# A change to a kernel

A Trainium2 kernel in raw Bass. Each change is traced through the code before it is run; then its result is given, and at the end why.

## The inputs

From the reference program:

~~~python
kernel_name = 'mk_xattn_ffn_d1_seqx_r8_2634f3'
~~~

The reference program's inputs, by name, type and shape:

~~~text
x: float32 [32, 56, 256]
ctx_2048: float32 [32, 1500, 256]
mask_BxS2_bf1: bool [32, 1500]
L0_xattn_Wq: float32 [256, 256]
L0_xattn_Wk: float32 [256, 64]
L0_xattn_Wv: float32 [256, 64]
L0_xattn_Wo: float32 [256, 256]
L0_ffn_gate_w: float32 [256, 32]
L0_ffn_wg: float32 [32, 256, 96]
L0_ffn_wu: float32 [32, 256, 96]
L0_ffn_wd: float32 [32, 96, 256]
L0_ffn_sg: float32 [256, 192]
L0_ffn_su: float32 [256, 192]
L0_ffn_sd: float32 [192, 256]
~~~

## The kernel

This version passes the check below. Parts that the changes do not touch are left out, as marked.

~~~python
from contextlib import ExitStack
import numpy as np
import concourse.bass as bass
from concourse import mybir
F32 = mybir.dt.float32
BF16 = mybir.dt.bfloat16
U8 = mybir.dt.uint8
F32R = mybir.dt.float32r
ALU = mybir.AluOpType
ACT = mybir.ActivationFunctionType
AX_X = mybir.AxisListType.X
B, NQ, D = 32, 56, 256
NK = 1500
G, J, DH = 4, 4, 16
H = G * J
T = B * NQ
NT = T // 128
BLK = 448
NBLK = T // BLK
E, TOPK, FE, FS = 32, 6, 96, 192
HID = E * FE + FS
NH = -(-HID // 128)
HP = NH * 128
EPS = 1e-5
THIRD = [(0, 512), (512, 512), (1024, NK - 1024)]
CHUNK = [(c, min(128, NK - c)) for c in range(0, NK, 128)]
NC = len(CHUNK)
QH = H * NQ
TQ = 2 * NQ
NU = 3 * 2 * G
# ... lines 31 to 51 left out
    last = sum(cost[w[0]] for w in work) - UNITS_END
    order, done, n = [], 0, 0
# ... lines 54 to 63 left out
UNITS_BEGIN, UNITS_END, UNITS_BURST = 80, 330, 2
KV_STEPS = (2, 6, 10)
ORDER = batch_order()
QBANDS = [0, 0, 0, 1, 1, 2]
NBAND = len(QBANDS)
BANDS = NBAND * DH
EXTRA = BANDS
MASKROW = EXTRA + 12
ROWS = MASKROW + 1
MASKED = -2.0 ** 100
VSTEPS = [1, 2, 4]
UP = list(range(16, 32)) * 2
CREDIT = 2
def _dram_in(nc, name, shape, dt):
    return nc.dram_tensor(name, shape, dt, kind="ExternalInput").ap()
def build(nc, x_nat, x_tr, ctx_tr, mask, w_q, w_kv, w_o, gate_w, w_moe, c_ident, c_identb, c_krows,
          c_qrows, c_sel, out_tr):
    ctx = ExitStack()
    with ctx:
        def sb(name, shape, dt, scope=ctx):
            return scope.enter_context(nc.sbuf_tensor(name, shape, dt))
        def sem(name):
            return ctx.enter_context(nc.semaphore(name))
        ident = sb("ident", [128, 128], F32)
        identb = sb("identb", [128, 128], BF16)
        wq = sb("wq", [128, 2, D], F32)
        wkv = sb("wkv", [128, 2, 128], F32)
        wo = sb("wo", [128, J, D], F32)
        gate = sb("gate", [128, 2, E], F32)
        resid = sb("resid", [128, 2, T], F32)
        attn = sb("attn", [128, J, T], F32)
        stats = sb("stats", [128, NT, 6], F32)
        mv = sb("mv", [128, NT, 2], F32)
        var = sb("var", [128, NT], F32)
        std = sb("std", [128, NT], F32)
        rstd = sb("rstd", [128, NT], F32)
        newt = sb("newt", [128, NT], F32)
        warm = sb("warm", [1, 2], F32)
        att = ExitStack()
        qst = sb("qst", [ROWS, H, T], BF16, att)
# ... lines 104 to 123 left out
        xnat = attn_flat[:, 0:NT * D].rearrange("p (n d) -> p n d", d=D)
        xnT = attn_flat[:, NT * D:NT * D + 2 * T].rearrange("p (h t) -> p h t", h=2)
# ... lines 126 to 128 left out
        att.close()
        wmoe = sb("wmoe", [128, NH, 6, 128], F32)
        assert NH * 6 * 128 * 4 <= H * T * 2 + 2 * 2 * NK * 4
        x1nat, x2T = xnat, xnT
        score = sb("score", [128, NT, E + 2], F32)
        top8 = sb("top8", [128, NT, 8], F32)
        rest = sb("rest", [128, NT, E + 2], F32)
        chosen = sb("chosen", [128, NT, E], F32)
        wsum = sb("wsum", [128, NT], F32)
        wrec = sb("wrec", [128, NT], F32)
        cres = sb("cres", [128, NT, E], F32)
        cparts = sb("cparts", [128, NT, 3 * E], BF16)
        combine = sb("combine", [3 * E + 1, T], BF16)
        sel = sb("sel", [3 * E + 1, HP], BF16)
        silu = [sb(f"silu{p}", [128, BLK], F32) for p in range(2)]
        gated = sb("gated", [128, BLK], F32)
        hid = sb("hid", [128, BLK], F32)
        x2p = [sb(f"x2p{a}", [128, 2, T], F32R) for a in range(2)]
        hidp = [[sb(f"hidp{p}{a}", [128, BLK], F32R) for a in range(2)] for p in range(2)]
        wgup = [[sb(f"wgup{p}{a}", [128, 4, 128], F32R) for a in range(2)] for p in range(2)]
        wdp = [[sb(f"wdp{p}{a}", [128, 2, 128], F32R) for a in range(2)] for p in range(2)]
        stp = [ctx.enter_context(nc.psum_tensor(f"stp{p}", [128, 2, 512], F32)) for p in range(2)]
        sbk = [ctx.enter_context(nc.psum_tensor(f"sbk{p}", [128, 512], F32)) for p in range(2)]
        obk = ctx.enter_context(nc.psum_tensor("obk", [128, 512], F32))
        misc = ctx.enter_context(nc.psum_tensor("misc", [128, 512], F32))
        sbkb = sbk[0][:, :].bitcast(BF16)
        qbank = [stp[0][:, 0, :], stp[0][:, 1, :], stp[1][:, 0, :], stp[1][:, 1, :]]
        k_parts = nc.dram_tensor("k_parts", (2, 3, DH * G, NK), BF16, kind="Internal").ap()
        q_parts = nc.dram_tensor("q_parts", (2, 128, 3, T), BF16, kind="Internal").ap()
        mask_bias = nc.dram_tensor("mask_bias", (B, NK), BF16, kind="Internal").ap()
# ... lines 159 to 168 left out
        vec = sem("vec")
        var_done = sem("var_done")
        std_done = sem("std_done")
        xn_done = sem("xn_done")
        xt_ready = sem("xt_ready")
        xt_done = sem("xt_done")
# ... lines 175 to 198 left out
        norm_step = sem("norm_step")
        y_ready = sem("y_ready")
        res_done = sem("res_done")
        x1t_ready = sem("x1t_ready")
        x1_done = sem("x1_done")
        lg_ready = sem("lg_ready")
        score_done = sem("score_done")
        cp_done = sem("cp_done")
        ct_ready = sem("ct_ready")
        ct_done = sem("ct_done")
        sel_in = sem("sel_in")
        NWP = 4
        WP = [(n * NH // NWP, (n + 1) * NH // NWP) for n in range(NWP)]
        w_in = [sem(f"w_in{n}") for n in range(NWP)]
        gu_ready = sem("gu_ready")
        x2_high = sem("x2_high")
        x2_cut = sem("x2_cut")
        gu_cut = [sem("gu_high"), sem("gu_low")]
        d_cut = [sem("d_high"), sem("d_low")]
        silu_done = sem("silu_done")
# ... lines 219 to 223 left out
        def first_batch(part):
            part(-2, -1, 0, kv=True)
        def over_batches(eng, part):
            part(-1, -1, 1, kv=True, turn=True)
            part(-1, -1, 1, nxt=True)
            part(0, 0, 0, now=True, nxt=True, turn=True, kv=True)
            part(1, 0, 1, now=True, nxt=True, turn=True, kv=True, end=True)
            with eng.Fori(1, B // 2 - 1) as i:
                for p in range(2):
                    part(2 * i + p, i, p, now=True, nxt=True, turn=True, kv=True, end=True)
            part(B - 2, B // 2 - 1, 0, now=True, nxt=True, turn=True, end=True)
            part(B - 1, B // 2 - 1, 1, now=True, end=True)
            part(B, B // 2, 0, end=True)
        def included(now, nxt, turn, kv, end):
            has = {"st": now, "pv": now, "u": nxt, "qb": nxt, "mx": nxt, "kv": kv, "last": end, "o": end}
            return [w for w in ORDER if (turn if w == ("vt", 2) else kv if w[0] == "vt" else has[w[0]])]
        def wait_weights(eng, k):
            for n, (a, _) in enumerate(WP):
                if k == a:
                    eng.wait_ge(w_in[n], 16)
        @block.sync
        def _(sync):
            def load_kvin(p):
                sync.dma_start(kvin[p][:, :, :], ctx_tr[p].rearrange("(h p) k -> p h k", p=128)) \
                    .then_inc(kvin_in[p], 16)
            sync.dma_start(maskin, mask).then_inc(mask_in, 16)
            sync.dma_start(xnat, x_nat.rearrange("(n p) d -> p n d", p=128)).then_inc(x_in, 16)
            sync.dma_start(ident[:, :], c_ident).then_inc(wkv_in, 16)
            sync.dma_start(wkv[:, :, :], w_kv.rearrange("(h p) n -> p h n", p=128)).then_inc(wkv_in, 16)
            load_kvin(0)
# ... lines 254 to 286 left out
            def row(a, r):
                return a[bass.ds(r, 1), :]
            def load_ctx(r, n):
                sync.wait_ge(kv_ready, 3 * (r - 1))
                src = ctx_tr[bass.ds(r, 1)].rearrange("o (h p) k -> p (o h) k", p=128)
                sync.dma_start(kvin[n][:, :, :], src).then_inc(kvin_in[n], 16)
# ... lines 293 to 317 left out
        def _(pe):
            def turn(src, n, banks, ready, before, base):
                pe.wait_ge(before, base + 2 * n + 2)
                if n >= 2:
                    pe.wait_ge(xt_done, base // 2 + n - 1)
                for a in range(2):
                    for h in range(2):
                        mm = pe.transpose(banks[n % 2][:, h * 256 + a * 128:h * 256 + a * 128 + 128],
                                          src[:, 2 * n + a, h * 128:h * 128 + 128], ident[:, :])
                mm.then_inc(ready, 1)
            def scores(b, p, c):
                k0, ks = CHUNK[c]
                if c == 0:
                    pe.wait_ge(qmax_done, b + 1)
                pe.wait_ge(exp_done, NC * b + c - 1 + CREDIT)
                for g in range(G):
                    mm = pe.matmul(stp[c % 2][0:ks, g // 2, (g % 2) * 224:(g % 2) * 224 + 224],
                                   kst[p][:, g, k0:k0 + ks], qb[p][:, g * 224:g * 224 + 224], start=True, stop=True)
                mm.then_inc(st_ready, 1)
# ... lines 337 to 359 left out
            def project(b, i, p, t, h):
                k0, ks = THIRD[t]
                if h == 0:
                    if not isinstance(b, int) or b or t:
                        pe.wait_ge(v_done, 4 * b + (VSTEPS[t - 1] if t else 0))
                    if t == 0:
                        pe.wait_ge(kvin_in[p], 16 * (i + 1))
                mm = pe.matmul(misc[:, 0:ks], wkv[:, h, :], kvin[p][:, h, k0:k0 + ks], start=(h == 0), stop=(h == 1))
                if h == 1:
                    mm.then_inc(kv_ready, 1)
            def turn_v(b, p, t):
                pe.wait_ge(kv_out, 2 * (3 * b + t) + 2)
                for a in range(4):
                    ks = CHUNK[4 * t + a][1]
                    mm = pe.transpose(misc[0:ks, a * 128:a * 128 + 128],
                                      kvf[(p + t) % 2][:, a * 128:a * 128 + ks], ident[:, :])
                mm.then_inc(vt_ready, 1)
            def turn_max(b):
                pe.wait_ge(nmax_step, 5 * (b + 1))
                for q in range(2 * G):
                    mm = pe.transpose(sbkb[EXTRA:EXTRA + 3, q * TQ:q * TQ + TQ], nparts[:, q, :],
                                      identb[0:TQ, 0:TQ])
                mm.then_inc(nmaxT_ready, 1)
# ... lines 383 to 402 left out
            for n in range(NT // 2):
                turn(xnat, n, sbk, xt_ready, xn_done, 0)
            pe.wait_ge(xt_done, NT // 2)
            pe.wait_ge(wq_in, 16)
            for m in range(2):
                for t in range(NBLK):
                    if m:
                        pe.wait_ge(q_out, 2 * (NBLK * (m - 1) + t + 1))
                    for h in range(2):
                        mm = pe.matmul(qbank[t][:, 0:BLK], wq[:, h, m * 128:m * 128 + 128],
                                       xnT[:, h, bass.ds(t * BLK, BLK)], start=(h == 0), stop=(h == 1))
                    mm.then_inc(q_ready, 1)
            pe.wait_ge(q_out, 4 * NBLK)
            pe.wait_ge(small_in, 48)
            pe.wait_ge(rows_in, 48)
            over_batches(pe, part)
            for t in range(NBLK):
                pe.wait_ge(norm_step, 4 * B)
                if t >= 2:
                    pe.wait_ge(res_done, t - 1)
                for h in range(2):
                    for j in range(J):
                        mm = pe.matmul(stp[t % 2][:, h, 0:BLK], wo[:, j, h * 128:h * 128 + 128],
                                       attn[:, j, bass.ds(t * BLK, BLK)], start=(j == 0), stop=(j == J - 1))
                mm.then_inc(y_ready, 1)
            pe.wait_ge(res_done, NBLK)
            for n in range(NT // 2):
                if n >= 2:
                    pe.wait_ge(x1_done, n - 1)
                for a in range(2):
                    for h in range(2):
                        c0 = (2 * n + a) * 128
                        mm = pe.transpose(sbk[n % 2][:, a * 256 + h * 128:a * 256 + h * 128 + 128],
                                          resid[:, h, c0:c0 + 128], ident[:, :])
                mm.then_inc(x1t_ready, 1)
            pe.wait_ge(x1_done, NT // 2)
            for n in range(NT // 2):
                turn(x1nat, n, sbk, xt_ready, xn_done, NT)
            pe.wait_ge(xt_done, NT)
            for n in range(NT):
                for h in range(2):
                    mm = pe.matmul(misc[:, n * E:n * E + E], x2T[:, h, n * 128:n * 128 + 128], gate[:, h, :],
                                   start=(h == 0), stop=(h == 1))
            mm.then_inc(lg_ready, 1)
            pe.wait_ge(cp_done, 1)
            pe.wait_ge(score_done, 1)
            combT = [obk[:, :].bitcast(BF16), misc[:, :].bitcast(BF16)]
            for n in range(NT):
                mm = pe.transpose(combT[n // 8][0:3 * E, n % 8 * 128:n % 8 * 128 + 128], cparts[:, n, :], identb[:, :])
            mm.then_inc(ct_ready, 1)
            pe.wait_ge(ct_done, 2)
            pe.wait_ge(sel_in, 16)
            pe.wait_ge(x2_cut, NT // 2)
            PARTS = [(0, 0), (0, 1), (1, 0)]
            def down(s, k):
                pe.wait_ge(hid_step, 4 * s + 4)
                pe.wait_ge(d_cut[1], s + 1)
                for h in range(2):
                    for n, (a, z) in enumerate(PARTS):
                        mm = pe.matmul([obk, misc][h][:, 0:BLK], wdp[k % 2][a][:, h, :], hidp[k % 2][z][:, :],
                                       start=(k == 0 and n == 0), stop=(k == NH - 1 and n == 2))
                mm.then_inc(down_done, 1)
            def tiles(t, first):
                for k in range(NH):
                    s = NH * t + k
# ... lines 468 to 488 left out
        def _(act):
            act.wait_ge(ones_set, 1)
            for n in range(CREDIT):
                nc.scalar.activation(warm[:, n:n + 1], warm[:, n:n + 1], ACT.Exp).then_inc(exp_done, 1)
            act.wait_ge(var_done, 1)
            nc.scalar.activation(std[:, :], var[:, :], ACT.Sqrt).then_inc(std_done, 1)
            def take_v(b, p, t):
                act.wait_ge(vt_ready, 3 * b + t + 1)
                for a, z, ks in ([(0, 4, 128)] if t < 2 else [(0, 3, 128), (3, 4, CHUNK[-1][1])]):
                    nc.scalar.copy(vaug[p][0:ks, 4 * t + a:4 * t + z, :, 0:DH],
                                          misc[0:ks, :].rearrange("k (c w g d) -> k c w g d", w=2, g=G, d=DH)
                                          [:, a:z, 1]).then_inc(v_done, 1)
            def part(b, i, p, now=False, nxt=False, turn=False, kv=False, end=False):
                for w in included(now, nxt, turn, kv, end):
                    if w[0] == "st":
                        c = w[1]
                        ks = CHUNK[c][1]
                        act.wait_ge(st_ready, NC * b + c + 1)
                        nc.scalar.activation(probs[c % 2][0:ks, :].rearrange("k (a n) -> k a n", a=2),
                                             stp[c % 2][0:ks, :, 0:448], ACT.Exp).then_inc(exp_done, 1)
                    elif w[0] == "vt" and w[1] == 2:
                        take_v(b + 1, (p + 1) % 2, 2)
                    elif w[0] == "vt":
                        take_v(b + 2, p, w[1])
                    elif w[0] == "kv" and w[2] == 1:
# ... lines 514 to 523 left out
                        nc.scalar.copy(kvf[n][:, 0:ts], misc[:, 0:ts]).then_inc(kv_out, 1)
            act.wait_ge(ones_set, 4)
            first_batch(part)
            for n in range(NT // 2):
                act.wait_ge(xt_ready, n + 1)
                nc.scalar.copy(xnT[:, :, n * 256:n * 256 + 256],
                               sbk[n % 2][:, :].rearrange("p (h t) -> p h t", h=2)).then_inc(xt_done, 1)
            for k in range(2 * NBLK):
                m, t = divmod(k, NBLK)
                act.wait_ge(q_ready, k + 1)
                nc.scalar.mul(qparts[m][:, 0, t * BLK:t * BLK + BLK], qbank[t][:, 0:BLK], DH ** -0.5) \
                    .then_inc(q_out, 1)
                if k >= 2:
                    act.wait_ge(q_cut, 3 * (k - 1))
                nc.scalar.mul(qf[k % 2][:, :], qbank[t][:, 0:BLK], DH ** -0.5).then_inc(q_out, 1)
            over_batches(act, part)
            for n in range(NT // 2):
                act.wait_ge(x1t_ready, n + 1)
                nc.scalar.copy(x1nat[:, 2 * n:2 * n + 2, :],
                               sbk[n % 2][:, :].rearrange("p (a d) -> p a d", a=2)).then_inc(x1_done, 1)
            act.wait_ge(var_done, 2)
            nc.scalar.activation(std[:, :], var[:, :], ACT.Sqrt).then_inc(std_done, 1)
            for n in range(NT // 2):
                act.wait_ge(xt_ready, NT // 2 + n + 1)
                nc.scalar.copy(x2p[0][:, :, n * 256:n * 256 + 256],
                               sbk[n % 2][:, :].rearrange("p (h t) -> p h t", h=2)).then_inc(x2_high, 1)
                nc.scalar.copy(x2T[:, :, n * 256:n * 256 + 256],
                               sbk[n % 2][:, :].rearrange("p (h t) -> p h t", h=2)).then_inc(xt_done, 1)
            act.wait_ge(lg_ready, 1)
            nc.scalar.activation(score[:, :, 0:E], misc[:, 0:NT * E].rearrange("p (n e) -> p n e", e=E),
                                 ACT.Sigmoid).then_inc(score_done, 1)
            def cut_gu(k):
                nc.scalar.copy(wgup[k % 2][0][:, :, :], wmoe[:, k, 0:4, :]).then_inc(gu_cut[0], 1)
            def cut_d(k):
                nc.scalar.copy(wdp[k % 2][0][:, :, :], wmoe[:, k, 4:6, :]).then_inc(d_cut[0], 1)
            def tiles(t, first):
                for k in range(NH):
                    act.wait_ge(gu_ready, NH * t + k + 1)
                    nc.scalar.activation(silu[k % 2][:, :], stp[k % 2][:, 0, 0:BLK], ACT.Silu).then_inc(silu_done, 1)
                    if first:
                        wait_weights(act, k + 2)
                    cut_gu((k + 2) % NH)
                    if not (first and k == 0):
                        cut_d((k - 1) % NH)
            wait_weights(act, 0)
            cut_gu(0)
            cut_gu(1)
# ... lines 571 to 576 left out
        def _(pool):
# ... lines 578 to 581 left out
            def take_q(b, p):
                nc.gpsimd.tensor_tensor(qs[p][:, :].rearrange("r (h q) -> r h q", h=H), qst[:, :, bass.ds(b * NQ, NQ)],
                                        zero[:, :].unsqueeze(2).to_broadcast([ROWS, H, NQ]), ALU.add) \
                    .then_inc(qs_done, 1)
            def part(b, i, p, now=False, nxt=False, turn=False, kv=False, end=False):
                for t in range(3 if kv else 0):
# ... lines 588 to 595 left out
                    nc.gpsimd.tensor_tensor(kparts[n][:, 1, 0:ts], kvf[n][0:64, 0:ts], kparts[n][:, 0, 0:ts],
                                            ALU.subtract).then_inc(k_cut, 1)
                    pool.wait_ge(k_cut, 3 * k + 2)
                    nc.gpsimd.tensor_tensor(kparts[n][:, 2, 0:ts], kres[:, 0:ts], kparts[n][:, 1, 0:ts],
                                            ALU.subtract).then_inc(k_cut, 1)
                    if now and t == 1:
                        pool.wait_ge(st_ready, NC * b + 1)
                        pool.wait_ge(qb_done, b + 1)
                        take_q(b + 2, p)
                if nxt and not now:
                    pool.wait_ge(ones_set, 4)
                    pool.wait_ge(rows_in, 48)
                    pool.wait_ge(qst_in, 16 * 2 * NBAND)
                    take_q(0, 0)
                    take_q(1, 1)
            first_batch(part)
            over_batches(pool, part)
            for n in range(NT // 2):
                pool.wait_ge(xt_done, NT // 2 + n + 1)
                c = slice(n * 256, n * 256 + 256)
                nc.gpsimd.tensor_tensor(x2p[1][:, :, c], x2T[:, :, c], x2p[0][:, :, c], ALU.subtract) \
                    .then_inc(x2_cut, 1)
            def cut_gu(s, k):
                pool.wait_ge(gu_cut[0], s + 1)
                nc.gpsimd.tensor_tensor(wgup[k % 2][1][:, :, :], wmoe[:, k, 0:4, :], wgup[k % 2][0][:, :, :],
                                        ALU.subtract).then_inc(gu_cut[1], 1)
            def cut_d(s, k):
                pool.wait_ge(d_cut[0], s + 1)
                nc.gpsimd.tensor_tensor(wdp[k % 2][1][:, :, :], wmoe[:, k, 4:6, :], wdp[k % 2][0][:, :, :],
                                        ALU.subtract).then_inc(d_cut[1], 1)
            def tiles(t, first):
                for k in range(NH):
                    s = NH * t + k
                    if first:
                        wait_weights(pool, k + 2)
                    cut_gu(s + 2, (k + 2) % NH)
                    if not (first and k == 0):
                        cut_d(s - 1, (k - 1) % NH)
# ... lines 634 to 641 left out
        def _(dve):
            step = [0]
            def own(ins):
                ins.then_inc(vec, 1)
                step[0] += 1
                return step[0]
            dve.wait_ge(mask_in, 16)
            nc.vector.tensor_scalar(maskb, maskin, -1.0, -MASKED, ALU.add, ALU.mult) \
                .then_inc(mask_cut, 1)
            def layer_norm(x, turn):
                for n in range(NT):
                    last = own(nc.vector.bn_stats(stats[:, n, :], x[:, n, :]))
                dve.wait_ge(vec, last)
                for n in range(NT):
                    last = own(nc.vector.bn_aggr(mv[:, n, :], stats[:, n, :]))
                dve.wait_ge(vec, last)
                nc.vector.tensor_scalar(var[:, :], mv[:, :, 1], EPS, None, ALU.add).then_inc(var_done, 1)
                dve.wait_ge(std_done, turn)
                dve.wait_ge(vec, own(nc.vector.reciprocal(rstd[:, :], std[:, :])))
                dve.wait_ge(vec, own(nc.vector.tensor_tensor(newt[:, :], rstd[:, :], rstd[:, :], ALU.mult)))
                dve.wait_ge(vec, own(nc.vector.tensor_tensor(newt[:, :], newt[:, :], var[:, :], ALU.mult)))
                dve.wait_ge(vec, own(nc.vector.tensor_scalar(newt[:, :], newt[:, :], -0.5, 1.5, ALU.mult, ALU.add)))
                dve.wait_ge(vec, own(nc.vector.tensor_tensor(rstd[:, :], rstd[:, :], newt[:, :], ALU.mult)))
                for n in range(NT):
                    nc.vector.tensor_scalar(x[:, n, :], x[:, n, :], mv[:, n, 0:1], rstd[:, n:n + 1],
                                            ALU.subtract, ALU.mult).then_inc(xn_done, 1)
            dve.wait_ge(x_in, 16)
            layer_norm(xnat, 1)
            for k in range(2 * NBLK):
                m, t = divmod(k, NBLK)
                q = qparts[m][:, :, t * BLK:t * BLK + BLK]
                dve.wait_ge(q_out, 2 * (k + 1))
                nc.vector.tensor_tensor(qres[:, :], qf[k % 2][:, :], q[:, 0], ALU.subtract).then_inc(q_cut, 1)
                dve.wait_ge(q_cut, 3 * k + 1)
                nc.vector.tensor_copy(q[:, 1], qres[:, :]).then_inc(q_cut, 1)
                dve.wait_ge(q_cut, 3 * k + 2)
                nc.vector.tensor_tensor(q[:, 2], qres[:, :], q[:, 1], ALU.subtract).then_inc(q_cut, 1)
                dve.wait_ge(q_cut, 3 * k + 3)
            nc.vector.memset(nmax[:, :], 0.0).then_inc(o_done, 1)
# ... lines 681 to 699 left out
            def finish(b, n):
                if n == 0:
                    dve.wait_ge(pv_ready, b + 1)
                    nc.vector.tensor_copy(attn[:, :, bass.ds(b * NQ, NQ)],
                                          obk[:, 0:224].rearrange("p (j q) -> p j q", j=J)).then_inc(norm_step, 1)
                    nc.vector.stream_shuffle(ssum, obk[:, 0:224], UP).then_inc(o_done, 1)
                elif n < 3:
                    if n == 1:
                        dve.wait_ge(o_done, b + 2)
                    c = slice((n - 1) * 112, n * 112)
                    nc.vector.reciprocal(srec[:, c], ssum[:, c]).then_inc(norm_step, 1)
                else:
                    o = attn[:, :, bass.ds(b * NQ, NQ)]
                    dve.wait_ge(norm_step, 4 * b + 3)
                    nc.vector.tensor_tensor(o, o, srec.rearrange("p (j q) -> p j q", j=J), ALU.mult) \
                        .then_inc(norm_step, 1)
            def part(b, i, p, now=False, nxt=False, turn=False, kv=False, end=False):
                bn = b + 1
                for w in included(now, nxt, turn, kv, end):
                    if w[0] == "u":
                        t, q = divmod(w[1], 2 * G)
                        dve.wait_ge(s_ready, NU * bn + w[1] + 1)
                        nc.vector.tensor_reduce(maxp[:, q, t:t + 1], sbk[w[1] % 2][0:TQ, 0:THIRD[t][1]], AX_X,
                                                ALU.max).then_inc(max_done, 1)
                    elif w[0] == "qb":
                        dve.wait_ge(qs_done, bn + 1)
# ... lines 726 to 731 left out
                        finish(b - 1, w[1])
            over_batches(dve, part)
            dve.wait_ge(resid_in, 16)
            for t in range(NBLK):
                dve.wait_ge(y_ready, t + 1)
                r = resid[:, :, bass.ds(t * BLK, BLK)]
                nc.vector.tensor_tensor(r, r, stp[t % 2][:, :, 0:BLK], ALU.add).then_inc(res_done, 1)
            dve.wait_ge(x1_done, NT // 2)
            layer_norm(x1nat, 2)
            own(nc.vector.memset(combine[3 * E:3 * E + 1, :], 1.0))
            dve.wait_ge(vec, own(nc.vector.memset(score[:, :, E:E + 2], 2.0)))
            dve.wait_ge(score_done, 1)
            for n in range(NT):
                last = own(nc.vector.max(top8[:, n, :], score[:, n, :]))
            dve.wait_ge(vec, last)
            for n in range(NT):
                last = own(nc.vector.match_replace(rest[:, n, :], top8[:, n, :], score[:, n, :], -1.0))
            own(nc.vector.tensor_reduce(wsum[:, :], top8[:, :, 2:8], AX_X, ALU.add))
            dve.wait_ge(vec, step[0])
            own(nc.vector.scalar_tensor_tensor(out=chosen[:, :, :], in0=rest[:, :, 0:E], scalar=0.0,
                                               in1=score[:, :, 0:E], op0=ALU.is_lt, op1=ALU.mult))
            dve.wait_ge(vec, own(nc.vector.tensor_scalar(wsum[:, :], wsum[:, :], 1e-20, None, ALU.add)))
            dve.wait_ge(vec, own(nc.vector.reciprocal(wrec[:, :], wsum[:, :])))
            dve.wait_ge(vec, own(nc.vector.tensor_tensor(chosen[:, :, :], chosen[:, :, :],
                                                         wrec[:, :].unsqueeze(2).to_broadcast([128, NT, E]), ALU.mult)))
            dve.wait_ge(vec, own(nc.vector.tensor_copy(cparts[:, :, 0:E], chosen[:, :, :])))
            dve.wait_ge(vec, own(nc.vector.tensor_tensor(cres[:, :, :], chosen[:, :, :], cparts[:, :, 0:E],
                                                         ALU.subtract)))
            dve.wait_ge(vec, own(nc.vector.tensor_copy(cparts[:, :, E:2 * E], cres[:, :, :])))
            nc.vector.tensor_tensor(cparts[:, :, 2 * E:3 * E], cres[:, :, :], cparts[:, :, E:2 * E], ALU.subtract) \
                .then_inc(cp_done, 1)
            dve.wait_ge(ct_ready, 1)
            for n, bank, w in [(0, obk, 1024), (1, misc, T - 1024)]:
                nc.vector.tensor_copy(combine[0:3 * E, n * 1024:n * 1024 + w],
                                      bank[:, :].bitcast(BF16)[0:3 * E, 0:w]).then_inc(ct_done, 1)
            dve.wait_ge(ct_done, 2)
            def output(t):
                dve.wait_ge(down_done, NH * (t + 1))
                for h in range(2):
                    r = resid[:, h, bass.ds(t * BLK, BLK)]
                    ins = nc.vector.tensor_tensor(r, r, [obk, misc][h][:, 0:BLK], ALU.add)
                    if h == 0:
                        ins.then_inc(vec, 1)
                ins.then_inc(out_done, 1)
            def tiles(t, first):
                for k in range(NH):
                    s = NH * t + k
                    dve.wait_ge(silu_done, s + 1)
                    nc.vector.tensor_tensor(gated[:, :], silu[k % 2][:, :], stp[k % 2][:, 1, 0:BLK],
                                            ALU.mult).then_inc(hid_step, 1)
                    dve.wait_ge(hid_step, 4 * s + 1)
                    nc.vector.tensor_tensor(hid[:, :], gated[:, :], sbk[k % 2][:, 0:BLK], ALU.mult) \
# ... lines 784 to 798 left out
def _bf16_parts(a):
    a = np.asarray(a, np.float64)
    parts = []
    for _ in range(3):
        h = a.astype(NP_BF16)
        parts.append(h)
        a = a - h.astype(np.float64)
    return parts
# ... lines 807 to 830 left out
def kernel(x, ctx_2048, mask_BxS2_bf1, L0_xattn_Wq, L0_xattn_Wk, L0_xattn_Wv, L0_xattn_Wo, L0_ffn_gate_w,
# ... lines 832 to 834 left out
    def f(a):
        return np.asarray(a)
    def wide(routed, shared):
        a = np.concatenate([f(routed).transpose(1, 0, 2).reshape(D, E * FE), f(shared)], 1)
        return np.pad(a, ((0, 0), (0, HP - HID)))
# ... lines 840 to 842 left out
    wo = np.pad(f(L0_xattn_Wo).reshape(G, J, DH, D).transpose(0, 2, 1, 3), ((0, 0), (0, DH), (0, 0), (0, 0)))
# ... lines 844 to 861 left out
    out = nc.dram_tensor("out_tr", (D, T), F32, kind="ExternalOutput").ap()
# ... lines 863 to 866 left out
~~~

## The check

Each version is built for the chip and then run in the instruction-level simulator with its race detector on. The run must end, and the outputs must be finite and agree with the reference within bounds. A version can fail by a data race, a semaphore race, a deadlock, NaN or inf, wrong values, a read of memory that it has not written, or a refusal by the build. The simulator fills memory that was never written with NaN and refuses most reads of bytes that still belong to an earlier tile.

## Change 1, to the kernel above

~~~diff
--- before.py
+++ after.py
@@ -17,6 +17,8 @@
 NT = T // 128
 BLK = 448
 NBLK = T // BLK
+TM = BLK // 4
+NM = T // TM
 E, TOPK, FE, FS = 32, 6, 96, 192
 HID = E * FE + FS
 NH = -(-HID // 128)
@@ -91,13 +93,17 @@
         wo = sb("wo", [128, J, D], F32)
         gate = sb("gate", [128, 2, E], F32)
         resid = sb("resid", [128, 2, T], F32)
-        attn = sb("attn", [128, J, T], F32)
-        stats = sb("stats", [128, NT, 6], F32)
-        mv = sb("mv", [128, NT, 2], F32)
-        var = sb("var", [128, NT], F32)
-        std = sb("std", [128, NT], F32)
-        rstd = sb("rstd", [128, NT], F32)
-        newt = sb("newt", [128, NT], F32)
+        attn_scope = ExitStack()
+        attn = sb("attn", [128, J, T], F32, attn_scope)
+        attn_scope.close()
+        x2parts = sb("x2parts", [128, 4, T], F32R)
+        x2p = [x2parts[:, 0:2, :], x2parts[:, 2:4, :]]
+        stats = sb("stats", [128, NM, 6], F32)
+        mv = sb("mv", [128, NM, 2], F32)
+        var = sb("var", [128, NM], F32)
+        std = sb("std", [128, NM], F32)
+        rstd = sb("rstd", [128, NM], F32)
+        newt = sb("newt", [128, NM], F32)
         warm = sb("warm", [1, 2], F32)
         att = ExitStack()
         qst = sb("qst", [ROWS, H, T], BF16, att)
@@ -129,21 +135,22 @@
         att.close()
         wmoe = sb("wmoe", [128, NH, 6, 128], F32)
         assert NH * 6 * 128 * 4 <= H * T * 2 + 2 * 2 * NK * 4
-        x1nat, x2T = xnat, xnT
-        score = sb("score", [128, NT, E + 2], F32)
-        top8 = sb("top8", [128, NT, 8], F32)
-        rest = sb("rest", [128, NT, E + 2], F32)
-        chosen = sb("chosen", [128, NT, E], F32)
-        wsum = sb("wsum", [128, NT], F32)
-        wrec = sb("wrec", [128, NT], F32)
-        cres = sb("cres", [128, NT, E], F32)
-        cparts = sb("cparts", [128, NT, 3 * E], BF16)
+        x1nat = sb("x1nat", [TM, NM, D], F32)
+        x2T = [sb(f"x2T{p}", [128, 2, BLK], F32) for p in range(2)]
+        score = sb("score", [TM, NM, E + 2], F32)
+        top8 = sb("top8", [TM, NM, 8], F32)
+        rest = sb("rest", [TM, NM, E + 2], F32)
+        chosen = sb("chosen", [TM, NM, E], F32)
+        wsum = sb("wsum", [TM, NM], F32)
+        wrec = sb("wrec", [TM, NM], F32)
+        share = sb("share", [TM, NM, E], F32)
+        cres = sb("cres", [TM, NM, E], F32)
+        cparts = sb("cparts", [TM, NM, 3 * E], BF16)
         combine = sb("combine", [3 * E + 1, T], BF16)
         sel = sb("sel", [3 * E + 1, HP], BF16)
         silu = [sb(f"silu{p}", [128, BLK], F32) for p in range(2)]
         gated = sb("gated", [128, BLK], F32)
         hid = sb("hid", [128, BLK], F32)
-        x2p = [sb(f"x2p{a}", [128, 2, T], F32R) for a in range(2)]
         hidp = [[sb(f"hidp{p}{a}", [128, BLK], F32R) for a in range(2)] for p in range(2)]
         wgup = [[sb(f"wgup{p}{a}", [128, 4, 128], F32R) for a in range(2)] for p in range(2)]
         wdp = [[sb(f"wdp{p}{a}", [128, 2, 128], F32R) for a in range(2)] for p in range(2)]
@@ -201,9 +208,15 @@
         res_done = sem("res_done")
         x1t_ready = sem("x1t_ready")
         x1_done = sem("x1_done")
+        x2n_done = sem("x2n_done")
+        x2t_ready = sem("x2t_ready")
+        x2_high = sem("x2_high")
+        x2T_done = sem("x2T_done")
+        x2_cut = sem("x2_cut")
         lg_ready = sem("lg_ready")
         score_done = sem("score_done")
-        cp_done = sem("cp_done")
+        chosen_done = sem("chosen_done")
+        cp_step = sem("cp_step")
         ct_ready = sem("ct_ready")
         ct_done = sem("ct_done")
         sel_in = sem("sel_in")
@@ -211,8 +224,6 @@
         WP = [(n * NH // NWP, (n + 1) * NH // NWP) for n in range(NWP)]
         w_in = [sem(f"w_in{n}") for n in range(NWP)]
         gu_ready = sem("gu_ready")
-        x2_high = sem("x2_high")
-        x2_cut = sem("x2_cut")
         gu_cut = [sem("gu_high"), sem("gu_low")]
         d_cut = [sem("d_high"), sem("d_low")]
         silu_done = sem("silu_done")
@@ -416,43 +427,77 @@
             pe.wait_ge(small_in, 48)
             pe.wait_ge(rows_in, 48)
             over_batches(pe, part)
-            for t in range(NBLK):
-                pe.wait_ge(norm_step, 4 * B)
-                if t >= 2:
-                    pe.wait_ge(res_done, t - 1)
+            def project_out(t):
                 for h in range(2):
+                    if t:
+                        pe.wait_ge(res_done, 2 * t - 1 + h)
                     for j in range(J):
-                        mm = pe.matmul(stp[t % 2][:, h, 0:BLK], wo[:, j, h * 128:h * 128 + 128],
-                                       attn[:, j, bass.ds(t * BLK, BLK)], start=(j == 0), stop=(j == J - 1))
-                mm.then_inc(y_ready, 1)
-            pe.wait_ge(res_done, NBLK)
-            for n in range(NT // 2):
-                if n >= 2:
-                    pe.wait_ge(x1_done, n - 1)
-                for a in range(2):
+                        mm = pe.matmul(stp[0][:, h, 0:BLK], wo[:, j, h * 128:h * 128 + 128],
+                                       attn[:, j, t * BLK:t * BLK + BLK], start=(j == 0), stop=(j == J - 1))
+                    mm.then_inc(y_ready, 1)
+            def turn_x1(t):
+                pe.wait_ge(res_done, 2 * (t + 1))
+                if t:
+                    pe.wait_ge(x1_done, 2 * t)
+                for a in range(4):
                     for h in range(2):
-                        c0 = (2 * n + a) * 128
-                        mm = pe.transpose(sbk[n % 2][:, a * 256 + h * 128:a * 256 + h * 128 + 128],
-                                          resid[:, h, c0:c0 + 128], ident[:, :])
+                        c0 = t * BLK + a * TM
+                        mm = pe.transpose(sbk[a // 2][0:TM, a % 2 * 256 + h * 128:a % 2 * 256 + h * 128 + 128],
+                                          resid[:, h, c0:c0 + TM], ident[:, :])
                 mm.then_inc(x1t_ready, 1)
-            pe.wait_ge(x1_done, NT // 2)
-            for n in range(NT // 2):
-                turn(x1nat, n, sbk, xt_ready, xn_done, NT)
-            pe.wait_ge(xt_done, NT)
-            for n in range(NT):
-                for h in range(2):
-                    mm = pe.matmul(misc[:, n * E:n * E + E], x2T[:, h, n * 128:n * 128 + 128], gate[:, h, :],
-                                   start=(h == 0), stop=(h == 1))
-            mm.then_inc(lg_ready, 1)
-            pe.wait_ge(cp_done, 1)
-            pe.wait_ge(score_done, 1)
-            combT = [obk[:, :].bitcast(BF16), misc[:, :].bitcast(BF16)]
-            for n in range(NT):
-                mm = pe.transpose(combT[n // 8][0:3 * E, n % 8 * 128:n % 8 * 128 + 128], cparts[:, n, :], identb[:, :])
-            mm.then_inc(ct_ready, 1)
-            pe.wait_ge(ct_done, 2)
+            def turn_x2(t):
+                pe.wait_ge(x2n_done, 4 * (t + 1))
+                if t:
+                    pe.wait_ge(x2T_done, 2 * t)
+                for a in range(4):
+                    for h in range(2):
+                        mm = pe.transpose([obk, misc][h][:, a * TM:a * TM + TM],
+                                          x1nat[:, 4 * t + a, h * 128:h * 128 + 128], ident[0:TM, 0:TM])
+                mm.then_inc(x2t_ready, 1)
+            def route(t):
+                pe.wait_ge(x2T_done, 2 * (t + 1))
+                for a in range(4):
+                    for h in range(2):
+                        n = 4 * t + a
+                        mm = pe.matmul(stp[1][0:TM, 0, n * E:n * E + E], x2T[t % 2][:, h, a * TM:a * TM + TM],
+                                       gate[:, h, :], start=(h == 0), stop=(h == 1))
+                mm.then_inc(lg_ready, 1)
+            def turn_shares(t):
+                pe.wait_ge(cp_step, 5 * (t + 1))
+                for a in range(4):
+                    c0 = t * BLK + a * TM
+                    mm = pe.transpose(combT(c0), cparts[:, 4 * t + a, :], identb[0:TM, 0:TM])
+                mm.then_inc(ct_ready, 1)
+            def combT(c0):
+                n, c = divmod(c0, T // 2)
+                return [stp[1][:, 1, :], sbk[0][:, :]][n].bitcast(BF16)[0:3 * E, c:c + TM]
+            pe.wait_ge(norm_step, 4 * B)
+            project_out(0)
+            project_out(1)
+            turn_x1(0)
+            project_out(2)
+            turn_x1(1)
+            turn_x2(0)
+            route(0)
+            project_out(3)
+            turn_x1(2)
+            turn_x2(1)
+            route(1)
+            turn_shares(0)
+            turn_x1(3)
+            turn_x2(2)
+            route(2)
+            turn_shares(1)
+            turn_x2(3)
+            route(3)
+            pe.wait_ge(x1_done, 2 * NBLK)
+            turn_shares(2)
+            turn_shares(3)
+            pe.wait_ge(score_done, NBLK)
+            pe.wait_ge(ct_done, NBLK)
+            pe.wait_ge(res_done, 2 * NBLK)
             pe.wait_ge(sel_in, 16)
-            pe.wait_ge(x2_cut, NT // 2)
+            pe.wait_ge(x2_cut, NBLK)
             PARTS = [(0, 0), (0, 1), (1, 0)]
             def down(s, k):
                 pe.wait_ge(hid_step, 4 * s + 4)
@@ -537,21 +582,56 @@
                     act.wait_ge(q_cut, 3 * (k - 1))
                 nc.scalar.mul(qf[k % 2][:, :], qbank[t][:, 0:BLK], DH ** -0.5).then_inc(q_out, 1)
             over_batches(act, part)
-            for n in range(NT // 2):
-                act.wait_ge(x1t_ready, n + 1)
-                nc.scalar.copy(x1nat[:, 2 * n:2 * n + 2, :],
-                               sbk[n % 2][:, :].rearrange("p (a d) -> p a d", a=2)).then_inc(x1_done, 1)
-            act.wait_ge(var_done, 2)
-            nc.scalar.activation(std[:, :], var[:, :], ACT.Sqrt).then_inc(std_done, 1)
-            for n in range(NT // 2):
-                act.wait_ge(xt_ready, NT // 2 + n + 1)
-                nc.scalar.copy(x2p[0][:, :, n * 256:n * 256 + 256],
-                               sbk[n % 2][:, :].rearrange("p (h t) -> p h t", h=2)).then_inc(x2_high, 1)
-                nc.scalar.copy(x2T[:, :, n * 256:n * 256 + 256],
-                               sbk[n % 2][:, :].rearrange("p (h t) -> p h t", h=2)).then_inc(xt_done, 1)
-            act.wait_ge(lg_ready, 1)
-            nc.scalar.activation(score[:, :, 0:E], misc[:, 0:NT * E].rearrange("p (n e) -> p n e", e=E),
-                                 ACT.Sigmoid).then_inc(score_done, 1)
+            def take_x1(t):
+                act.wait_ge(x1t_ready, t + 1)
+                for a in range(2):
+                    nc.scalar.copy(x1nat[:, 4 * t + 2 * a:4 * t + 2 * a + 2, :],
+                                   sbk[a][0:TM, :].rearrange("p (a d) -> p a d", a=2)).then_inc(x1_done, 1)
+            def root(t):
+                c = slice(4 * t, 4 * t + 4)
+                act.wait_ge(var_done, t + 2)
+                nc.scalar.activation(std[0:TM, c], var[0:TM, c], ACT.Sqrt).then_inc(std_done, 1)
+            def take_x2(t):
+                act.wait_ge(x2t_ready, t + 1)
+                if t >= 2:
+                    act.wait_ge(lg_ready, t - 1)
+                    act.wait_ge(x2_cut, t - 1)
+                for h in range(2):
+                    nc.scalar.copy(x2T[t % 2][:, h, :], [obk, misc][h][:, 0:BLK]).then_inc(x2T_done, 1)
+                act.wait_ge(x2T_done, 2 * (t + 1))
+                for h in range(2):
+                    nc.scalar.copy(x2p[0][:, h, t * BLK:t * BLK + BLK], x2T[t % 2][:, h, :]).then_inc(x2_high, 1)
+            def take_scores(t):
+                act.wait_ge(lg_ready, t + 1)
+                nc.scalar.activation(score[:, 4 * t:4 * t + 4, 0:E],
+                                     stp[1][0:TM, 0, 4 * t * E:4 * (t + 1) * E].rearrange("p (n e) -> p n e", e=E),
+                                     ACT.Sigmoid).then_inc(score_done, 1)
+            def take_shares(t):
+                n, c = divmod(t * BLK, T // 2)
+                act.wait_ge(ct_ready, t + 1)
+                nc.scalar.copy(combine[0:3 * E, t * BLK:t * BLK + BLK],
+                               [stp[1][:, 1, :], sbk[0][:, :]][n].bitcast(BF16)[0:3 * E, c:c + BLK]) \
+                    .then_inc(ct_done, 1)
+            take_x1(0)
+            root(0)
+            take_x1(1)
+            root(1)
+            take_x2(0)
+            take_scores(0)
+            take_x1(2)
+            root(2)
+            take_x2(1)
+            take_scores(1)
+            take_shares(0)
+            take_x1(3)
+            root(3)
+            take_x2(2)
+            take_scores(2)
+            take_shares(1)
+            take_x2(3)
+            take_scores(3)
+            take_shares(2)
+            take_shares(3)
             def cut_gu(k):
                 nc.scalar.copy(wgup[k % 2][0][:, :, :], wmoe[:, k, 0:4, :]).then_inc(gu_cut[0], 1)
             def cut_d(k):
@@ -610,11 +690,24 @@
                     take_q(1, 1)
             first_batch(part)
             over_batches(pool, part)
-            for n in range(NT // 2):
-                pool.wait_ge(xt_done, NT // 2 + n + 1)
-                c = slice(n * 256, n * 256 + 256)
-                nc.gpsimd.tensor_tensor(x2p[1][:, :, c], x2T[:, :, c], x2p[0][:, :, c], ALU.subtract) \
+            for t in range(NBLK):
+                c = slice(t * BLK, t * BLK + BLK)
+                pool.wait_ge(x2_high, 2 * (t + 1))
+                nc.gpsimd.tensor_tensor(x2p[1][:, :, c], x2T[t % 2][:, :, :], x2p[0][:, :, c], ALU.subtract) \
                     .then_inc(x2_cut, 1)
+                n = slice(4 * t, 4 * t + 4)
+                w = wrec[:, n].unsqueeze(2).to_broadcast([TM, 4, E])
+                pool.wait_ge(chosen_done, t + 1)
+                nc.gpsimd.tensor_tensor(share[:, n], chosen[:, n], w, ALU.mult).then_inc(cp_step, 1)
+                pool.wait_ge(cp_step, 5 * t + 1)
+                nc.gpsimd.tensor_copy(cparts[:, n, 0:E], share[:, n]).then_inc(cp_step, 1)
+                pool.wait_ge(cp_step, 5 * t + 2)
+                nc.gpsimd.tensor_tensor(cres[:, n], share[:, n], cparts[:, n, 0:E], ALU.subtract).then_inc(cp_step, 1)
+                pool.wait_ge(cp_step, 5 * t + 3)
+                nc.gpsimd.tensor_copy(cparts[:, n, E:2 * E], cres[:, n]).then_inc(cp_step, 1)
+                pool.wait_ge(cp_step, 5 * t + 4)
+                nc.gpsimd.tensor_tensor(cparts[:, n, 2 * E:3 * E], cres[:, n], cparts[:, n, E:2 * E], ALU.subtract) \
+                    .then_inc(cp_step, 1)
             def cut_gu(s, k):
                 pool.wait_ge(gu_cut[0], s + 1)
                 nc.gpsimd.tensor_tensor(wgup[k % 2][1][:, :, :], wmoe[:, k, 0:4, :], wgup[k % 2][0][:, :, :],
@@ -648,25 +741,27 @@
             dve.wait_ge(mask_in, 16)
             nc.vector.tensor_scalar(maskb, maskin, -1.0, -MASKED, ALU.add, ALU.mult) \
                 .then_inc(mask_cut, 1)
-            def layer_norm(x, turn):
-                for n in range(NT):
-                    last = own(nc.vector.bn_stats(stats[:, n, :], x[:, n, :]))
+            def layer_norm(x, rows, tiles, turn, done):
+                c = slice(tiles[0], tiles[-1] + 1)
+                r = slice(0, rows)
+                for n in tiles:
+                    last = own(nc.vector.bn_stats(stats[r, n, :], x[:, n, :]))
                 dve.wait_ge(vec, last)
-                for n in range(NT):
-                    last = own(nc.vector.bn_aggr(mv[:, n, :], stats[:, n, :]))
+                for n in tiles:
+                    last = own(nc.vector.bn_aggr(mv[r, n, :], stats[r, n, :]))
                 dve.wait_ge(vec, last)
-                nc.vector.tensor_scalar(var[:, :], mv[:, :, 1], EPS, None, ALU.add).then_inc(var_done, 1)
+                nc.vector.tensor_scalar(var[r, c], mv[r, c, 1], EPS, None, ALU.add).then_inc(var_done, 1)
                 dve.wait_ge(std_done, turn)
-                dve.wait_ge(vec, own(nc.vector.reciprocal(rstd[:, :], std[:, :])))
-                dve.wait_ge(vec, own(nc.vector.tensor_tensor(newt[:, :], rstd[:, :], rstd[:, :], ALU.mult)))
-                dve.wait_ge(vec, own(nc.vector.tensor_tensor(newt[:, :], newt[:, :], var[:, :], ALU.mult)))
-                dve.wait_ge(vec, own(nc.vector.tensor_scalar(newt[:, :], newt[:, :], -0.5, 1.5, ALU.mult, ALU.add)))
-                dve.wait_ge(vec, own(nc.vector.tensor_tensor(rstd[:, :], rstd[:, :], newt[:, :], ALU.mult)))
-                for n in range(NT):
-                    nc.vector.tensor_scalar(x[:, n, :], x[:, n, :], mv[:, n, 0:1], rstd[:, n:n + 1],
-                                            ALU.subtract, ALU.mult).then_inc(xn_done, 1)
+                dve.wait_ge(vec, own(nc.vector.reciprocal(rstd[r, c], std[r, c])))
+                dve.wait_ge(vec, own(nc.vector.tensor_tensor(newt[r, c], rstd[r, c], rstd[r, c], ALU.mult)))
+                dve.wait_ge(vec, own(nc.vector.tensor_tensor(newt[r, c], newt[r, c], var[r, c], ALU.mult)))
+                dve.wait_ge(vec, own(nc.vector.tensor_scalar(newt[r, c], newt[r, c], -0.5, 1.5, ALU.mult, ALU.add)))
+                dve.wait_ge(vec, own(nc.vector.tensor_tensor(rstd[r, c], rstd[r, c], newt[r, c], ALU.mult)))
+                for n in tiles:
+                    nc.vector.tensor_scalar(x[:, n, :], x[:, n, :], mv[r, n, 0:1], rstd[r, n:n + 1],
+                                            ALU.subtract, ALU.mult).then_inc(done, 1)
             dve.wait_ge(x_in, 16)
-            layer_norm(xnat, 1)
+            layer_norm(xnat, 128, range(NT), 1, xn_done)
             for k in range(2 * NBLK):
                 m, t = divmod(k, NBLK)
                 q = qparts[m][:, :, t * BLK:t * BLK + BLK]
@@ -732,39 +827,45 @@
                         finish(b - 1, w[1])
             over_batches(dve, part)
             dve.wait_ge(resid_in, 16)
-            for t in range(NBLK):
-                dve.wait_ge(y_ready, t + 1)
-                r = resid[:, :, bass.ds(t * BLK, BLK)]
-                nc.vector.tensor_tensor(r, r, stp[t % 2][:, :, 0:BLK], ALU.add).then_inc(res_done, 1)
-            dve.wait_ge(x1_done, NT // 2)
-            layer_norm(x1nat, 2)
             own(nc.vector.memset(combine[3 * E:3 * E + 1, :], 1.0))
             dve.wait_ge(vec, own(nc.vector.memset(score[:, :, E:E + 2], 2.0)))
-            dve.wait_ge(score_done, 1)
-            for n in range(NT):
-                last = own(nc.vector.max(top8[:, n, :], score[:, n, :]))
-            dve.wait_ge(vec, last)
-            for n in range(NT):
-                last = own(nc.vector.match_replace(rest[:, n, :], top8[:, n, :], score[:, n, :], -1.0))
-            own(nc.vector.tensor_reduce(wsum[:, :], top8[:, :, 2:8], AX_X, ALU.add))
-            dve.wait_ge(vec, step[0])
-            own(nc.vector.scalar_tensor_tensor(out=chosen[:, :, :], in0=rest[:, :, 0:E], scalar=0.0,
-                                               in1=score[:, :, 0:E], op0=ALU.is_lt, op1=ALU.mult))
-            dve.wait_ge(vec, own(nc.vector.tensor_scalar(wsum[:, :], wsum[:, :], 1e-20, None, ALU.add)))
-            dve.wait_ge(vec, own(nc.vector.reciprocal(wrec[:, :], wsum[:, :])))
-            dve.wait_ge(vec, own(nc.vector.tensor_tensor(chosen[:, :, :], chosen[:, :, :],
-                                                         wrec[:, :].unsqueeze(2).to_broadcast([128, NT, E]), ALU.mult)))
-            dve.wait_ge(vec, own(nc.vector.tensor_copy(cparts[:, :, 0:E], chosen[:, :, :])))
-            dve.wait_ge(vec, own(nc.vector.tensor_tensor(cres[:, :, :], chosen[:, :, :], cparts[:, :, 0:E],
-                                                         ALU.subtract)))
-            dve.wait_ge(vec, own(nc.vector.tensor_copy(cparts[:, :, E:2 * E], cres[:, :, :])))
-            nc.vector.tensor_tensor(cparts[:, :, 2 * E:3 * E], cres[:, :, :], cparts[:, :, E:2 * E], ALU.subtract) \
-                .then_inc(cp_done, 1)
-            dve.wait_ge(ct_ready, 1)
-            for n, bank, w in [(0, obk, 1024), (1, misc, T - 1024)]:
-                nc.vector.tensor_copy(combine[0:3 * E, n * 1024:n * 1024 + w],
-                                      bank[:, :].bitcast(BF16)[0:3 * E, 0:w]).then_inc(ct_done, 1)
-            dve.wait_ge(ct_done, 2)
+            def add_attention(t):
+                for h in range(2):
+                    dve.wait_ge(y_ready, 2 * t + h + 1)
+                    r = resid[:, h, t * BLK:t * BLK + BLK]
+                    nc.vector.tensor_tensor(r, r, stp[0][:, h, 0:BLK], ALU.add).then_inc(res_done, 1)
+            def norm(t):
+                dve.wait_ge(x1_done, 2 * (t + 1))
+                layer_norm(x1nat, TM, range(4 * t, 4 * t + 4), t + 2, x2n_done)
+            def choose(t):
+                c = slice(4 * t, 4 * t + 4)
+                dve.wait_ge(score_done, t + 1)
+                for n in range(4 * t, 4 * t + 4):
+                    last = own(nc.vector.max(top8[:, n, :], score[:, n, :]))
+                dve.wait_ge(vec, last)
+                total = own(nc.vector.tensor_reduce(wsum[:, c], top8[:, c, 2:8], AX_X, ALU.add))
+                for n in range(4 * t, 4 * t + 4):
+                    last = own(nc.vector.match_replace(rest[:, n, :], top8[:, n, :], score[:, n, :], -1.0))
+                dve.wait_ge(vec, total)
+                total = own(nc.vector.tensor_scalar(wsum[:, c], wsum[:, c], 1e-20, None, ALU.add))
+                dve.wait_ge(vec, total)
+                total = own(nc.vector.reciprocal(wrec[:, c], wsum[:, c]))
+                dve.wait_ge(vec, total)
+                nc.vector.scalar_tensor_tensor(out=chosen[:, c, :], in0=rest[:, c, 0:E], scalar=0.0,
+                                               in1=score[:, c, 0:E], op0=ALU.is_lt, op1=ALU.mult) \
+                    .then_inc(chosen_done, 1)
+            add_attention(0)
+            add_attention(1)
+            norm(0)
+            add_attention(2)
+            norm(1)
+            choose(0)
+            add_attention(3)
+            norm(2)
+            choose(1)
+            norm(3)
+            choose(2)
+            choose(3)
             def output(t):
                 dve.wait_ge(down_done, NH * (t + 1))
                 for h in range(2):
~~~

### Trace

1. The diff, hunk by hunk.
 - Constants: TM = 112, NM = 16.
 - SBUF: `attn` in a scope closed at once; `x2parts` [128,4,T] F32R next; `x2p` becomes two slices of it; statistics get 16 columns.
 - SBUF after `wmoe`: own `x1nat` and two `x2T`; routing buffers become [112,16,...]; `share` is new.
 - Semaphores: `x2n_done`, `x2t_ready`, `x2T_done`, `chosen_done`, `cp_step` added, `cp_done` removed.
 - PE: four pipelined blocks on stp[0], sbk, obk/misc, stp[1] bank 0 (logits), stp[1] bank 1 and sbk[0] (shares).
 - ACT: `take_x1`, `root`, `take_x2`, `take_scores`, `take_shares`. Pool: cuts plus five share steps. DVE: per-block norm and choose; memsets moved earlier.

2. Space. `x2p` leaves 28672 bytes per partition. Added are x1nat 16384, x2T 7168, share 2048 and under 2 KiB of widening, about 27.2 KB. The sum after `att.close()` shrinks, and the attention scope moves up only by the widened statistics, under 100 bytes, so the build likely has room.

3. Does `x2parts` destroy `attn` too early? Both are 4*1792*4 = 28672 bytes from one stack position, so x2p[0] block t lies on attn[:,0:2] block t, and x2p[1] on attn[:,2:4]. After `norm_step` 4*B, only `project_out(t)` reads block t. ACT writes it after `x2t_ready` t+1, and `turn_x2(t)` follows `project_out(t)` on PE, where the Trainium skill's TensorE page says matmuls complete in program order. Pool's write follows `x2_high`. Closed by `act.wait_ge(x2t_ready, t + 1)`.

4. Early memsets on DVE: `score` and `combine` lie over attention buffers. DVE has passed `pv_ready` for the last batch, so PE, and the producers it waited on, have finished. The `sel` load is in left-out lines and its address moves; nothing can be judged there. Row 96 of `combine` reaches PE because DVE waits on `vec` before the first `res_done`.

5. stp[0]. `project_out(1)` h=0 waits res_done 1, h=1 waits 2; block 3 waits 6 and 7. DVE increments once per (t,h), giving 2(t-1)+h+1 for the block before. The counts agree, and h selects a bank of its own. y_ready 2t+h+1 also agrees, ending at 8.

6. sbk for x1. `turn_x1(t)` waits res_done 2(t+1) and x1_done 2t; ACT increments twice per block. Columns: a%2*256 + h*128, last 384..511. Transposes take [128,112] to [112,128]. Closed by `pe.wait_ge(x1_done, 2 * t)`.

7. Norm. var_done is 1 from the first norm, then t+2; `root(t)` waits t+2, and DVE waits std_done t+2. x2n_done counts 4 per block, so `turn_x2` waits 4, 8, 12, 16. Each in-place step has its `vec` wait. Operands use the same 112 rows.

8. x2T slots. Block 2 reuses slot 0: ACT waits lg_ready 1 (`route(0)` read it) and x2_cut 1 (Pool read it, after x2_high 2, so ACT's own copies are done). Block 3 waits 2 and 2. obk and misc are rewritten only after x2T_done 2t. Closed.

9. Logits in stp[1] bank 0. Would `route(1)` write while `take_scores(0)` reads the same bank? `route(1)` waits x2T_done 4, from `take_x2(1)`, which stands after `take_scores(0)` in ACT's FIFO, with copies and a root between. `route(2)` and `route(3)` have the same shape with `take_scores(1)` and `(2)`. Group order within the bank: each h=0/h=1 pair finishes before the next start. The ACT order serves as the closing edge, ending at score_done 4.

10. Choose and Pool. wsum waits for top8; the mask runs after the reciprocal's `vec` count, which exceeds the match_replace counts. Pool waits `chosen_done` t+1, and each share step waits for cp_step 5t+1..5t+4. Pool operands are all SBUF. `share`, `cres` and `cparts` are written before their reads.

11. Deadlock, by running the queues. PE po0, po1, x1(0) lets ACT take_x1(0) feed norm(0); po2 feeds add_attention(2) and norm(1), then root(1), take_x2(0), route(0), take_scores(0), choose(0). po3 feeds add_attention(3), norm(2), root(2), take_x2(1), route(1), choose(1). `turn_shares(0)` needs only Pool t=0. Block 3 follows with x1_done 6, x2n_done 16, cp_step 20. No cycle appears.

12. Shares in stp[1] bank 1. combT places blocks 0 and 1 there at bf16 columns 0 and 448. Does `turn_shares(1)` write that bank while `take_shares(0)` reads it? Before it, PE ran `route(2)`, waiting x2T_done 6 from `take_x2(2)`, which is after `take_shares(0)` on ACT. Closed by that wait.

13. Shares in sbk[0]. Blocks 2 and 3 give divmod(896,896) = (1,0) and divmod(1344,896) = (1,448): both in sbk[0], partitions 0..95. PE runs `turn_shares(2)` and `turn_shares(3)` back to back. The second waits only `pe.wait_ge(cp_step, 5 * (t + 1))`, 20. ACT's `take_shares(2)` waits ct_ready 3, then reads sbk[0] columns 0..447. Does cp_step 20 imply that read? It comes from Pool t=3, from chosen_done 4, from choose(3), from score_done 4, from `take_scores(3)`, which stands before `take_shares(2)` on ACT. Nothing in that chain requires ct_done 3. The earlier `x1_done` 8 concerns old x1 reads only, and `pe.wait_ge(ct_done, NBLK)` comes after both.

14. Would disjoint columns save it? The Trainium skill's PSUM page says a TensorE write and a ScalarE read of one bank and quadrant at once is a collision even at different columns, and that the hardware does not arbitrate. Bytes 0..895 and 896..1791 share the one 2 KiB bank, quadrants 0 to 2. Pool's five steps for block 3 may delay the second transposes, but that is timing and not an edge.

15. Tail. PE waits score_done 4, ct_done 4, res_done 8 and x2_cut 4 before the expert tiles, covering stp, sbk, and x2p; obk and misc were covered by x2T_done 8 in route(3).

16. Weighing: the x2parts alias, slots, counts and queues close. The one open place is sbk[0], where `turn_shares(3)` writes and `take_shares(2)` reads with no ordering in that direction. The forecast is a PSUM bank race there; the remaining doubt is whether the detector reports it when Pool's latency separates the accesses.

Verdict before the run: it fails with a data race (chance of passing: 24 in 100).

### Result

The version read memory that it had not written, or went out of bounds.

~~~text
RuntimeError: Attempt to read data for sbuf tensor var (id: 17) accessed memory that's partially uninitialized
~~~

## Trying a fix

The message says that a read of the SBUF tensor `var` met bytes that are partly unwritten. The change widened `var` from `[128, NT]` to `[128, NM]`, 14 columns to 16. The first norm, `layer_norm(xnat, 128, range(NT), 1, xn_done)`, now writes `var[r, c]` with `c` = 0..13. ACT then waits for `var_done` 1 and still executes `nc.scalar.activation(std[:, :], var[:, :], ACT.Sqrt)`, which reads columns 14 and 15 as well. Their first writer is `norm(3)`, far later. The widened declaration `var = sb("var", [128, NM], F32)` set it off. The repair has to bound the first square root to the columns that norm writes. Filling the spare columns would only feed unused values, and narrower statistics would break block 3. `root`, `layer_norm` and the routing steps are already sliced per block, so no other printed place has this slip.

~~~diff
--- before.py
+++ after.py
@@ -537,5 +537,5 @@
                 nc.scalar.activation(warm[:, n:n + 1], warm[:, n:n + 1], ACT.Exp).then_inc(exp_done, 1)
             act.wait_ge(var_done, 1)
-            nc.scalar.activation(std[:, :], var[:, :], ACT.Sqrt).then_inc(std_done, 1)
+            nc.scalar.activation(std[:, 0:NT], var[:, 0:NT], ACT.Sqrt).then_inc(std_done, 1)
             def take_v(b, p, t):
                 act.wait_ge(vt_ready, 3 * b + t + 1)
~~~

The square root now reads exactly the 14 columns written before `var_done` 1, and the reciprocal reads the same 14 of `std`. No count or size changes. The risk is what the early stop hid: `turn_shares(3)` may write `sbk[0]` while `take_shares(2)` reads other columns of that bank, as step 13 found, and the left-out load of `sel` has a new address. A detector that goes by bytes would let the first pass, so a pass is somewhat likelier than not. Chance of passing: 58 in 100.

The patched version failed with a data race.

~~~text
PsumBankConflict: PSUM bank conflict (core 0): PE WRITE(sbk0) and the earlier Activation READ(sbk0) both use PSUM bank 4, partitions 0-31, and nothing orders them: the earlier instruction is Activation instruction #765 and engine PE is only synchronized with Activation instructions through #764. Two engines may not access one 2048-byte PSUM bank within the same 32-partition quadrant at the same time, reads included and whether or not their bytes overlap (here partitions 0-95 on Activation and 0-95 on PE): the bank is one single-ported RAM per partition and the hardware does not arbitrate. On trn2 the NEFF runs to completion and NRT reports TRAINIUM_NC_ERROR_TYPE_PSUM_COLLISION (NRT_EXEC_COMPLETED_WITH_ERR, code 1004), a colliding read can return corrupted data and a colliding Activation or DVE write is mostly dropped; measured for every pairing of a PE write, an Activation read or write and a DVE read or write in one block, clean across quadrants and across banks. Order the two with a semaphore wait, or put them on different banks. (neuron-cc's scheduler fences such pairs, in a pass 
~~~

### A second try, on top of the first

The unwritten read of `var` is gone, and a second fault that it hid now shows. The message, cut at its end, names a PE write and an earlier Activation read of `sbk0`, bank 4, partitions 0-31; PE is ordered only through Activation #764, and the read is #765. This is step 13's pair. `take_shares(2)` reads `sbk[0]`, while `turn_shares(3)` writes it after only `cp_step` 20. That count comes through `choose(3)` from `take_scores(3)`, which ACT executes just before `take_shares(2)`. The change set it off by placing blocks 2 and 3 in one bank and executing both turns back to back. PE needs `ct_done` 3 between them, since `pe.wait_ge(ct_done, NBLK)` comes too late. Blocks 0 and 1 in `stp[1]` are already ordered by `route(2)`, so one wait suffices.

~~~diff
--- before.py
+++ after.py
@@ -493,4 +493,5 @@
             pe.wait_ge(x1_done, 2 * NBLK)
             turn_shares(2)
+            pe.wait_ge(ct_done, 3)
             turn_shares(3)
             pe.wait_ge(score_done, NBLK)
~~~

`ct_done` reaches 3 only when `take_shares(2)` has read `sbk[0]`, so the later transposes cannot meet that read. The wait cannot close a cycle: `take_shares(2)` needs `ct_ready` 3, which `turn_shares(2)` gives before the new wait, and ACT's earlier work needs nothing from `turn_shares(3)`. The later wait for 4 still matches. What remains is the expert tail and the left-out `sel` and weight loads at moved addresses, which leaves a modest doubt. Chance of passing: 87 in 100.

The patched version passed the check.

The patched version passed the check; it was not run on a chip. The run of the first try, with the first edit alone, got past the read of `var`, and its message bears out step 13. The first edit removes a read of two columns whose results nothing used. The second makes the missing edge: the third count of `ct_done` comes from `take_shares(2)`. Given up is the overlap of `turn_shares(3)` with that copy. The pass does not show that the left-out loads keep a margin at their moved addresses.

## Why change 1 failed

Two rules decide the case. The first is the check's: an activation such as this square root may not read memory before it is written. In the original passing kernel, `var` was `[128, NT]`, so the whole-tensor square root read exactly what DVE had written.

On a chip (not run), the code shows no damage from this read: the first norm reads `std` only in columns 0..13, and `root(3)` rewrites columns 12..15 on the 112 rows used before they are read.

The second is in the Trainium skill's PSUM page: two engines may not use one bank in one quadrant at once, even at different columns. Before the change, PE turned all the shares into `obk` and `misc` and raised `ct_ready` once, after the last transpose. The copies out waited for that count, and PE waited for `ct_done` 2 before going on. The change split this into four turns and copies and kept the closing wait only at the end. On a chip that pair could collide.

The trace in hindsight. Step 1 recorded "statistics get 16 columns", but no step asked which unchanged lines use those names whole. Step 7 checked only the counts, "var_done is 1 from the first norm, then t+2", the `vec` waits and the row slices. It assumed the first square root still matched its input. Setting `range(NT)` with NT = 14 beside `var = sb("var", [128, NM], F32)` and `var[:, :]` would have shown two unwritten columns before the run.

Step 5 also miscounts: with `2 * t - 1 + h`, block 3 waits for 5 and 6, not 6 and 7. Its conclusion stands, since 2(t-1)+h+1 is the same value. Step 16 is false where it calls `sbk[0]` the one open place: the read of `var` was open too, and it stopped the first run.

Steps 13 and 14 hold. The run of the first try reported their missing edge, so the forecast named a real fault, though not the first to show. It also settles the doubt of step 16: Pool's latency did not keep the detector from reporting the pair. The patched version orders it with `pe.wait_ge(ct_done, 3)`.

To carry over. When a change widens a shared buffer, search the unchanged lines for whole-tensor reads such as `var[:, :]` and compare each with the columns actually written before it. When two engines take turns on one PSUM bank and quadrant, check that each turn is ordered, directly or through other waits, after the other engine's last access there.
